# A change to a kernel

A Trainium2 kernel in Tile for eight cores. Each change is traced through the code before it is run; then its result is given, and at the end why.

## The inputs

From the reference program:

~~~python
kernel_name = 'mk_conv_seq_d1_conv_nchw384_r4_a9dfc2'
~~~

The reference program's inputs, by name, type and shape, before any split over the cores:

~~~text
x: bfloat16 [32, 96, 56, 56]
L0_conv_g1: bfloat16 [96]
L0_conv_b1: bfloat16 [96]
L0_conv_w_qkv: bfloat16 [96, 288]
L0_conv_b_qkv: bfloat16 [288]
L0_conv_w_proj: bfloat16 [96, 96]
L0_conv_b_proj: bfloat16 [96]
L0_conv_g2: bfloat16 [96]
L0_conv_b2: bfloat16 [96]
L0_conv_w_fc1: bfloat16 [96, 192]
L0_conv_b_fc1: bfloat16 [192]
L0_conv_w_fc2: bfloat16 [192, 96]
L0_conv_b_fc2: bfloat16 [96]
~~~

## The kernel

This version passes the check below.

~~~python
import numpy as np
import concourse.bass as bass
import concourse.tile as tile
from concourse import mybir
from concourse.libnrt import (
    PhysicalAddress,
    get_dma_mask_from_physical,
    logical_to_physical_core_id,
)
BF = mybir.dt.bfloat16
F32 = mybir.dt.float32
I32 = mybir.dt.int32
ACT = mybir.ActivationFunctionType
ALU = mybir.AluOpType
N_IMG = 4
C = 96
T = 3136
TP = 3584
BT = 392
PRE = "L0_conv_"
def input_shard_spec():
    return {"x": (("core_a", "core_b", "hbm"), None, None, None)}
def _constants():
    eye = np.eye(128, dtype=np.float32)
    center = np.eye(96, dtype=np.float32) - 1.0 / 96.0
    onehot = np.zeros((96, 7), np.float32)
    onehot[:, 3] = 1.0
    hmask = np.zeros((96, 4), np.float32)
    for p in range(96):
        hmask[p, (p // 8) % 4] = 1.0
    mj = np.zeros((96, 3, 64), np.float32)
    mi = np.zeros((96, 3, 4, 49), np.float32)
    reg = np.zeros((3, 49), np.int64)
    for r in range(7):
        for c in range(7):
            reg[0, r * 7 + c] = int(c >= 4)
            reg[1, r * 7 + c] = int(r >= 4)
            reg[2, r * 7 + c] = 2 * int(r >= 4) + int(c >= 4)
    for g in range(3):
        for t in range(3):
            for k in range(4):
                ind = (reg[t] == k).astype(np.float32)
                if not ind.any():
                    continue
                mj[32 * g + k, t, :49] = -100.0 * (1.0 - ind)
                mi[32 * g + k, t, :, :] = ind[None, :]
    return eye, center, onehot, hmask, mj.reshape(96, -1), mi.reshape(96, -1)
def kernel(tc, ins, outs):
    nc = tc.nc
    x_in = ins["x"]
    out = outs[0]
    P = lambda k: ins[PRE + k]
    stage = nc.dram_tensor("stage_in", [7, N_IMG, 2, C, T // 2], BF)
    from contextlib import ExitStack
    with ExitStack() as es:
        es.enter_context(nc.allow_low_precision(reason="bf16 activations"))
        const = es.enter_context(tc.tile_pool(name="const", bufs=1))
        sb = es.enter_context(tc.tile_pool(name="sb", bufs=2))
        dr = es.enter_context(tc.tile_pool(name="dr", bufs=2, space=bass.MemoryType.DRAM))
        psS = es.enter_context(tc.tile_pool(name="psS", bufs=2, space=bass.MemoryType.PSUM))
        psM = es.enter_context(tc.tile_pool(name="psM", bufs=4, space=bass.MemoryType.PSUM))
        def mm_psum(parts=128, cols=512, dt=F32):
            return psM.tile([parts, cols], dt, name="mm", tag="mm")
        xn = []
        for n in range(N_IMG):
            t = sb.tile([C, 56, 56], BF, name="xn")
            nc.sync.dma_start(out=t[:, 0:53, :], in_=x_in[n, :, 3:56, :])
            nc.sync.dma_start(out=t[:, 53:56, :], in_=x_in[n, :, 0:3, :])
            xn.append(t)
        eye, center, onehot, hmask, mj, mi = _constants()
        def const_load(name, arr, dt):
            src = nc.inline_tensor(arr, name=name + "_src")
            t = const.tile(list(arr.shape), dt, name=name)
            nc.gpsimd.dma_start(t[:], src[:])
            return t
        identb = const_load("identb", eye, BF)
        centf = const_load("centf", center, F32)
        oneh = const_load("oneh", onehot, BF)
        hm = const_load("hm", hmask, F32)
        mjt = const_load("mjt", mj, BF)
        mit = const_load("mit", mi, BF)
        def col_load(key, lo, hi):
            t16 = const.tile([hi - lo, 1], BF, name=f"{key}{lo}_h")
            nc.scalar.dma_start(out=t16[:], in_=P(key)[lo:hi].rearrange("(c o) -> c o", o=1))
            t = const.tile([hi - lo, 1], F32, name=f"{key}{lo}_f")
            nc.vector.tensor_copy(out=t[:], in_=t16[:])
            return t16, t
        wqkv_b = const.tile([C, 288], BF, name="wqkv_b")
        nc.scalar.dma_start(out=wqkv_b[:], in_=P("w_qkv")[:, :])
        wp = const.tile([C, C], BF, name="wp")
        nc.scalar.dma_start(out=wp[:], in_=P("w_proj")[:, :])
        w1_b = const.tile([C, 192], BF, name="w1_b")
        nc.scalar.dma_start(out=w1_b[:], in_=P("w_fc1")[:, :])
        w2a = const.tile([128, C], BF, name="w2a")
        nc.scalar.dma_start(out=w2a[:], in_=P("w_fc2")[0:128, :])
        w2b = const.tile([128, 2, C], BF, name="w2b")
        nc.vector.memset(w2b[:], 0.0)
        nc.scalar.dma_start(out=w2b[0:64, 0, :], in_=P("w_fc2")[128:192, :])
        nc.scalar.dma_start(out=w2b[64:128, 1, :], in_=P("w_fc2")[128:192, :])
        g1h, g1 = col_load("g1", 0, 96)
        b1h, b1 = col_load("b1", 0, 96)
        g2h, g2 = col_load("g2", 0, 96)
        b2h, b2 = col_load("b2", 0, 96)
        _, bq = col_load("b_qkv", 0, 96)
        _, bk = col_load("b_qkv", 96, 192)
        _, bv = col_load("b_qkv", 192, 288)
        _, bp = col_load("b_proj", 0, 96)
        _, bf1a = col_load("b_fc1", 0, 128)
        bf1b16 = const.tile([128, 1], BF, name="bf1b16")
        for h in range(2):
            nc.scalar.dma_start(out=bf1b16[64 * h:64 * h + 64, :],
                                in_=P("b_fc1")[128:192].rearrange("(c o) -> c o", o=1))
        _, bf2 = col_load("b_fc2", 0, 96)
        epsc = const.tile([128, 1], F32, name="epsc")
        nc.vector.memset(epsc[:], 1e-5)
        wgf = const.tile([C, 288], F32, name="wgf")
        nc.vector.tensor_scalar(out=wgf[:], in0=wqkv_b[:], scalar1=g1[:], scalar2=None, op0=ALU.mult)
        ps = mm_psum()
        nc.tensor.matmul(ps[0:96, 0:288], lhsT=centf[:], rhs=wgf[:], start=True, stop=True)
        wq = const.tile([C, 96], BF, name="wq")
        nc.vector.tensor_scalar(out=wq[:], in0=ps[0:96, 0:96], scalar1=8 ** -0.5, scalar2=None, op0=ALU.mult)
        wkv = const.tile([C, 192], BF, name="wkv")
        nc.vector.tensor_copy(out=wkv[:], in_=ps[0:96, 96:288])
        w1f = const.tile([C, 192], F32, name="w1f")
        nc.vector.tensor_scalar(out=w1f[:], in0=w1_b[:], scalar1=g2[:], scalar2=None, op0=ALU.mult)
        ps = mm_psum()
        nc.tensor.matmul(ps[0:96, 0:192], lhsT=centf[:], rhs=w1f[:], start=True, stop=True)
        w1 = const.tile([C, 192], BF, name="w1")
        nc.vector.tensor_copy(out=w1[:], in_=ps[0:96, 0:192])
        ps = mm_psum()
        for i in range(3):
            nc.tensor.matmul(ps[0:96, 2 * i:2 * i + 1], lhsT=wqkv_b[:, 96 * i:96 * i + 96], rhs=b1h[:],
                             start=True, stop=True)
        nc.tensor.matmul(ps[0:128, 8:9], lhsT=w1_b[:, 0:128], rhs=b2h[:], start=True, stop=True)
        nc.tensor.matmul(ps[0:64, 10:11], lhsT=w1_b[:, 128:192], rhs=b2h[:], start=True, stop=True)
        nc.tensor.matmul(ps[64:128, 10:11], lhsT=w1_b[:, 128:192], rhs=b2h[:], start=True, stop=True)
        qb = const.tile([C, 1], F32, name="qb")
        nc.vector.tensor_scalar(out=qb[:], in0=ps[0:96, 0:1], scalar1=bq[:], scalar2=8 ** -0.5,
                                op0=ALU.add, op1=ALU.mult)
        kb = const.tile([C, 1], F32, name="kb")
        nc.vector.tensor_scalar(out=kb[:], in0=ps[0:96, 2:3], scalar1=bk[:], scalar2=None, op0=ALU.add)
        vb = const.tile([C, 1], F32, name="vb")
        nc.vector.tensor_scalar(out=vb[:], in0=ps[0:96, 4:5], scalar1=bv[:], scalar2=None, op0=ALU.add)
        fb1a = const.tile([128, 1], F32, name="fb1a")
        nc.vector.tensor_scalar(out=fb1a[:], in0=ps[:, 8:9], scalar1=bf1a[:], scalar2=None, op0=ALU.add)
        fb1b = const.tile([128, 1], F32, name="fb1b")
        nc.vector.tensor_tensor(out=fb1b[:], in0=ps[:, 10:11], in1=bf1b16[:], op=ALU.add)
        wpf = const.tile([C, C], F32, name="wpf")
        nc.vector.tensor_copy(out=wpf[:], in_=wp[:])
        ps = mm_psum()
        nc.tensor.matmul(ps[0:96, 0:1], lhsT=wpf[:], rhs=vb[:], start=True, stop=True)
        pb = const.tile([C, 1], F32, name="pb")
        nc.vector.tensor_scalar(out=pb[:], in0=ps[0:96, 0:1], scalar1=bp[:], scalar2=None, op0=ALU.add)
        NB = 3
        kpads, vbds, pts = [], [], []
        for i in range(NB):
            t = const.tile([C, 8, 64], BF, name=f"kpad{i}")
            nc.gpsimd.memset(t[:], 0.0)
            kpads.append(t)
            t = const.tile([128, 4, 2, 12, 9], BF, name=f"vbd{i}")
            nc.gpsimd.memset(t[:], 0.0)
            nc.gpsimd.memset(t[0:49, :, 0, :, 8:9], 1.0)
            nc.gpsimd.memset(t[64:113, :, 1, :, 8:9], 1.0)
            vbds.append(t)
        NPT = 6
        for i in range(NPT):
            t = const.tile([128, 4 * 196 + 16], BF, name=f"pt{i}")
            nc.gpsimd.memset(t[:, 784:800], 1.0)
            pts.append(t)
        def padded(name, num, cols):
            ts = []
            for i in range(num):
                t = const.tile([C, cols], BF, name=f"{name}{i}")
                nc.gpsimd.memset(t[:, T:cols], 0.0)
                ts.append(t)
            return ts
        xss = padded("xs", 2, T + 16)
        xwp = padded("xw", 3, TP)
        fp = padded("f", 2, TP)
        xs2s = [const.tile([C, T], BF, name=f"xs2_{i}") for i in range(2)]
        qbds = []
        for i in range(2):
            t = const.tile([C, 4, T], BF, name=f"qbd{i}")
            (nc.vector if i == 0 else nc.gpsimd).memset(t[:], 0.0)
            qbds.append(t)
        ones = const.tile([C, 1], BF, name="ones")
        nc.vector.memset(ones[:], 1.0)
        def layernorm(src, dst):
            x2 = sb.tile([C, TP], BF, name="x2")
            nc.vector.tensor_tensor(out=x2[:], in0=src[:], in1=src[:], op=ALU.mult)
            st = mm_psum()
            for part, s in enumerate((src, x2)):
                v = s[:].rearrange("p (a c) -> p c a", c=28)
                for c in range(28):
                    k = part * 28 + c
                    nc.tensor.matmul(st[:, k:k + 1], lhsT=v[:, c, :], rhs=ones[:], start=True, stop=True)
            ms = sb.tile([128, 56], F32, name="ms")
            nc.vector.tensor_scalar(out=ms[:], in0=st[:, 0:56], scalar1=1.0 / 96, scalar2=None, op0=ALU.mult)
            var = sb.tile([128, 28], F32, name="var")
            sq = sb.tile([128, 28], F32, name="sq")
            y = sb.tile([128, 28], F32, name="y")
            nc.vector.tensor_tensor(out=sq[:], in0=ms[:, 0:28], in1=ms[:, 0:28], op=ALU.mult)
            nc.vector.tensor_tensor(out=var[:], in0=ms[:, 28:56], in1=sq[:], op=ALU.subtract)
            nc.vector.tensor_scalar(out=var[:], in0=var[:], scalar1=0.0, scalar2=1e-5, op0=ALU.max, op1=ALU.add)
            nc.vector.tensor_scalar(out=y[:].bitcast(I32), in0=var[:].bitcast(I32), scalar1=1, scalar2=None,
                                    op0=ALU.logical_shift_right)
            nc.vector.tensor_scalar(out=y[:].bitcast(I32), in0=y[:].bitcast(I32), scalar1=-1.0,
                                    scalar2=float(0x5F3759DF), op0=ALU.mult, op1=ALU.add)
            r = sb.tile([128, 28], BF, name="rr")
            for it in range(3):
                nc.vector.tensor_tensor(out=sq[:], in0=y[:], in1=y[:], op=ALU.mult)
                nc.vector.scalar_tensor_tensor(out=sq[:], in0=sq[:], scalar=-0.5, in1=var[:], op0=ALU.mult,
                                               op1=ALU.mult)
                nc.vector.scalar_tensor_tensor(out=(r if it == 2 else y)[:], in0=sq[:], scalar=1.5, in1=y[:],
                                               op0=ALU.add, op1=ALU.mult)
            rd = dr.tile([112, 28], BF, name="rd")
            nc.sync.dma_start(out=rd[:], in_=r[0:112, :])
            rb = sb.tile([C, T], BF, name="rb")
            nc.sync.dma_start(out=rb[:], in_=rd[:].rearrange("a b -> (a b)").partition_broadcast(C))
            yield
            for h in range(2):
                hs = slice(h * 1568, h * 1568 + 1568)
                nc.vector.tensor_tensor(out=dst[:, hs], in0=src[:, hs], in1=rb[:, hs], op=ALU.mult)
                yield
        def permute(n):
            xw = xwp[n % 3]
            d = xw[:, 0:T].rearrange("p (wr wc r c) -> p wr wc r c", wr=8, wc=8, r=7)
            s = xn[n][:].rearrange("p (wr r) c -> p wr r c", r=7)
            for wr in range(8):
                o_ = d[:, wr, 0:7].rearrange("p w r c -> p r w c")
                i_ = s[:, wr, :, 3:52].rearrange("p r (w c) -> p r w c", c=7)
                if n == 0 and wr % 2:
                    nc.vector.tensor_copy(out=o_, in_=i_)
                else:
                    nc.gpsimd.tensor_copy(out=o_, in_=i_)
                if wr % 2:
                    yield
            nc.gpsimd.tensor_copy(out=d[:, :, 7, :, 0:4], in_=s[:, :, :, 52:56])
            nc.gpsimd.tensor_copy(out=d[:, :, 7, :, 4:7], in_=s[:, :, :, 0:3])
            yield
        cnt = {"b": 0, "pt": 0}
        def qproj(n, xs):
            qt = sb.tile([C, T], BF, name="qt")
            for b in range(8):
                ps = mm_psum()
                nc.tensor.matmul(ps[0:96, 0:BT], lhsT=wq[:], rhs=xs[:, b * BT:b * BT + BT], start=True, stop=True)
                nc.vector.tensor_scalar(out=qt[:, b * BT:(b + 1) * BT], in0=ps[0:96, 0:BT], scalar1=qb[:],
                                        scalar2=None, op0=ALU.add)
                if b % 4 == 3:
                    hs = slice((b - 3) * BT, (b + 1) * BT)
                    for r in range(4):
                        for g in range(3):
                            rows = slice(32 * g + 8 * r, 32 * g + 8 * r + 8)
                            nc.sync.dma_start(out=qbds[n % 2][rows, r, hs], in_=qt[rows, hs])
                    yield
        def band(n, wr):
            xw, xs, f, qbd = xwp[n % 3], xss[n % 2], fp[n % 2], qbds[n % 2]
            t0 = wr * BT
            kp = kpads[cnt["b"] % NB]
            vbd = vbds[cnt["b"] % NB]
            cnt["b"] += 1
            ps = mm_psum()
            nc.tensor.matmul(ps[0:96, 0:BT], lhsT=wkv[:, 0:96], rhs=xs[:, t0:t0 + BT], start=True, stop=True)
            nc.vector.tensor_copy(out=kp[:, :, 0:49], in_=ps[0:96, 0:BT].rearrange("p (w j) -> p w j", j=49))
            ps = mm_psum()
            wins = [[(dp * 4 + y), (dp * 4 + 2 + y)] for dp in range(2) for y in range(2)]
            for pr in range(4):
                for w in range(2):
                    win = wins[pr][w]
                    nc.tensor.matmul(ps[64 * w:64 * w + 64, 96 * pr:96 * pr + 96],
                                     lhsT=xs[:, t0 + win * 49:t0 + win * 49 + 64], rhs=wkv[:, 96:192],
                                     start=True, stop=True)
            for w in range(2):
                s = slice(64 * w, 64 * w + 49)
                (nc.vector.tensor_copy if w else nc.scalar.copy)(out=vbd[s, :, w, :, 0:8],
                                      in_=ps[s, 0:384].rearrange("p (a h d) -> p a h d", a=4, h=12))
            ptg = []
            for g in range(3):
                S = psS.tile([128, 2, 512], F32, name="S")
                gs = slice(32 * g, 32 * g + 32)
                for pr in range(4):
                    for w in range(2):
                        win = wins[pr][w]
                        o = S[64 * w:64 * w + 64, pr // 2, (pr % 2) * 196:(pr % 2) * 196 + 196]
                        mt = (1 if wr == 7 else -1) if win < 7 else (2 if wr == 7 else 0)
                        nc.tensor.matmul(o, lhsT=kp[gs, win, :],
                                         rhs=qbd[gs, :, t0 + win * 49:t0 + win * 49 + 49],
                                         start=True, stop=(mt < 0))
                        if mt >= 0:
                            nc.tensor.matmul(o, lhsT=mjt[gs, mt * 64:mt * 64 + 64],
                                             rhs=mit[gs, mt * 196:mt * 196 + 196], start=False, stop=True)
                pt = pts[cnt["pt"] % NPT]
                cnt["pt"] += 1
                nc.scalar.activation(out=pt[:, 0:784].rearrange("p (a c) -> p a c", a=2), in_=S[:, :, 0:392],
                                     func=ACT.Exp)
                ptg.append(pt)
            ps = mm_psum()
            ov = ps[:, 0:432].rearrange("p (a w h e) -> p a w h e", a=2, w=2, h=12)
            for dp in range(2):
                for h in range(12):
                    for y in range(2):
                        pr = dp * 2 + y
                        c0 = pr * 196 + (h % 4) * 49
                        nc.tensor.matmul(ov[64 * y:64 * y + 64, dp, :, h, :],
                                         lhsT=ptg[h // 4][:, c0:c0 + 64], rhs=vbd[:, pr, :, h, :],
                                         start=True, stop=True)
            rs = sb.tile([128, 48], F32, name="rs", bufs=3)
            o2 = ps[:, 0:432].rearrange("p (b e) -> p b e", e=9)
            nc.vector.reciprocal(out=rs[:].rearrange("p (b o) -> p b o", o=1), in_=o2[:, :, 8:9])
            on = sb.tile([128, 4, 96], BF, name="on", bufs=3)
            nc.vector.tensor_tensor(out=on[:].rearrange("p a (h d) -> p (a h) d", d=8), in0=o2[:, :, 0:8],
                                    in1=rs[:].rearrange("p (b o) -> p b o", o=1).to_broadcast([128, 48, 8]),
                                    op=ALU.mult)
            pt_ = mm_psum(128, 512, BF)
            for a in range(4):
                nc.tensor.transpose(pt_[0:96, 128 * a:128 * a + 128], on[:, a, :], identb[:])
            ot = sb.tile([C, BT], BF, name="ot", bufs=3)
            nc.scalar.copy(out=ot[:].rearrange("p (w i) -> p w i", i=49),
                                  in_=pt_[0:96, :].rearrange("p (w i) -> p w i", i=64)[:, :, 0:49])
            ps = mm_psum()
            nc.tensor.matmul(ps[0:96, 0:BT], lhsT=wp[:], rhs=ot[:], start=True, stop=True)
            nc.vector.scalar_tensor_tensor(out=f[:, t0:t0 + BT], in0=ps[0:96, 0:BT], scalar=pb[:],
                                           in1=xw[:, t0:t0 + BT], op0=ALU.add, op1=ALU.add)
        def ln2(n):
            yield from layernorm(fp[n % 2], xs2s[n % 2])
        def mlp(n):
            f, xs2 = fp[n % 2], xs2s[n % 2]
            for half in range(2):
                ow = sb.tile([C, 28, 56], BF, name="ow")
                for bp2 in range(2):
                    t0 = half * 1568 + bp2 * 784
                    hb = mm_psum()
                    h1s = []
                    for k in range(2):
                        ha = mm_psum()
                        nc.tensor.matmul(ha[:, 0:BT], lhsT=w1[:, 0:128], rhs=xs2[:, t0 + k * BT:t0 + k * BT + BT],
                                         start=True, stop=True)
                        nc.tensor.matmul(hb[64 * k:64 * k + 64, 0:BT], lhsT=w1[:, 128:192],
                                         rhs=xs2[:, t0 + k * BT:t0 + k * BT + BT], start=True, stop=True)
                        h1 = sb.tile([128, BT], BF, name="h1", bufs=4)
                        nc.scalar.activation(out=h1[:], in_=ha[:, 0:BT], func=ACT.Gelu, bias=fb1a[:])
                        h1s.append(h1)
                    h2 = sb.tile([128, BT], BF, name="h2", bufs=2)
                    nc.scalar.activation(out=h2[:], in_=hb[:, 0:BT], func=ACT.Gelu, bias=fb1b[:])
                    for k in range(2):
                        tt = t0 + k * BT
                        ps = mm_psum()
                        nc.tensor.matmul(ps[0:96, 0:BT], lhsT=w2a[:], rhs=h1s[k][:], start=True, stop=False)
                        nc.tensor.matmul(ps[0:96, 0:BT], lhsT=w2b[:, k, :], rhs=h2[:], start=False, stop=True)
                        o = sb.tile([C, BT], BF, name="o", bufs=3)
                        nc.vector.scalar_tensor_tensor(out=o[:], in0=ps[0:96, 0:BT], scalar=bf2[:],
                                                       in1=f[:, tt:tt + BT], op0=ALU.add, op1=ALU.add)
                        lr = (bp2 * 2 + k) * 7
                        d = ow[:, lr:lr + 7, :]
                        s = o[:].rearrange("p (w r c) -> p r w c", w=8, r=7)
                        nc.gpsimd.tensor_copy(out=d[:, :, 3:52].rearrange("p r (w c) -> p r w c", c=7),
                                              in_=s[:, :, 0:7, :])
                        nc.gpsimd.tensor_copy(out=d[:, :, 52:56], in_=s[:, :, 7, 0:4])
                        nc.gpsimd.tensor_copy(out=d[:, :, 0:3], in_=s[:, :, 7, 4:7])
                yield n, half, ow
        groups = [list(range(8))]
        tcc = es.enter_context(tc.collective(replica_groups=groups, shared_outs=[stage[:]], sems=2 * N_IMG))
        def rows_out(imgs, half):
            if half == 0:
                return [((0, 28), (3, 31))]
            return [((0, 25), (31, 56)), ((25, 28), (0, 3))]
        def emit_out(n, half, ow):
            ch = n * 2 + half
            if ow is not None:
                for (a0, a1), (i0, i1) in rows_out(n, half):
                    nc.sync.dma_start(out=out[n, :, i0:i1, :], in_=ow[:, a0:a1, :])
            for arm in tc.SwitchCoreId([mybir.EngineType.Pool, mybir.EngineType.SP], n=256):
                rank = arm.logical % 8
                base = arm.logical - rank
                phys = [logical_to_physical_core_id(base + r, arm.node_id_4) for r in range(8)]
                pa = PhysicalAddress.from_phys(phys[0], node_id=arm.node_id_4)
                if rank:
                    if ow is not None:
                        tcc.remote_dma(stage[rank - 1, n, half], ow[:].rearrange("p a b -> p (a b)"),
                                       remote_sem=tcc.sems[ch], pid=pa.pnc, routing_id=pa.rid,
                                       dma_engine_mask=get_dma_mask_from_physical(phys[rank], phys[0]))
                elif ch > 0:
                    if ch == 1:
                        tcc.wait_entry_barrier(synchronizes=[stage[:]])
                    pn, ph = divmod(ch - 1, 2)
                    inc = sum(bin(get_dma_mask_from_physical(phys[r], phys[0])).count("1") for r in range(1, 8))
                    tcc.wait_inc(tcc.sems[ch - 1], inc, acquire=[stage[:, pn, ph]])
                    for (a0, a1), (i0, i1) in rows_out(pn, ph):
                        dst = out[:, :, i0:i1, :].rearrange("(r m) c a b -> m c r (a b)", m=4)[pn, :, 1:8, :]
                        src = stage[:, pn, ph, :, a0 * 56:a1 * 56].rearrange("r c t -> c r t")
                        nc.sync.dma_start(out=dst, in_=src)
        def prep(n):
            yield from permute(n)
            yield from layernorm(xwp[n % 3], xss[n % 2])
            yield from qproj(n, xss[n % 2])
        def drain(g):
            for _ in g:
                pass
        def step(g, k=1):
            for _ in range(k):
                next(g, None)
        with tc.manual_schedule(engines={mybir.EngineType.Activation}):
            drain(prep(0))
            for n in range(N_IMG + 1):
                nxt = prep(n + 1) if n + 1 < N_IMG else iter(())
                l2 = ln2(n - 1) if n else iter(())
                for b in range(8):
                    if n < N_IMG:
                        band(n, b)
                    if b == 0:
                        step(l2)
                    if b == 2:
                        drain(l2)
                    if b == 3 and n:
                        for item in mlp(n - 1):
                            emit_out(*item)
                    step(nxt, 2)
                drain(nxt)
            emit_out(N_IMG, 0, None)
~~~

## The check

Each version is built for the chip and then run in the instruction-level simulator with its race detector on. The run must end, and the outputs must be finite and agree with the reference within bounds. A version can fail by a data race, a semaphore race, a deadlock, NaN or inf, wrong values, a read of memory that it has not written, or a refusal by the build. The simulator fills memory that was never written with NaN and refuses most reads of bytes that still belong to an earlier tile. Tile gives a tile its slot at its first write; tiles of one tag take their slots in the order in which the code first writes them, while other ready work may be reordered; a deadlock over slots is found when the kernel is built. The race detector takes semaphore waits and drains, with what follows from them, as order. Queue order serves between TensorE's matmuls and transposes, except in the row-tile case below; on another engine it does not order a compute instruction's write after an earlier compute instruction's read, whatever the distance. It also counts as data races, when nothing orders them, two engines on one PSUM bank and 32-partition quadrant, reads included; two matmuls from different row tiles of one tiling mode into one bank and quadrant; and two Pool instructions in which different Q7 cores both read or both write the same 16 partitions, the cores being counted from each operand's start partition. A wait on an engine's compute instruction covers its earlier compute instructions. Most reads of SBUF or PSUM bytes last written under another tensor's name are refused, padding included.

## Change 1, to the kernel above

~~~diff
--- before.py
+++ after.py
@@ -15,7 +15,7 @@
 N_IMG = 4
 C = 96
 T = 3136
-TP = 3584
+HP = 1792
 BT = 392
 PRE = "L0_conv_"
 def input_shard_spec():
@@ -167,16 +167,20 @@
             t = const.tile([128, 4 * 196 + 16], BF, name=f"pt{i}")
             nc.gpsimd.memset(t[:, 784:800], 1.0)
             pts.append(t)
-        def padded(name, num, cols):
+        xss = []
+        for i in range(2):
+            t = const.tile([C, T + 16], BF, name=f"xs{i}")
+            nc.gpsimd.memset(t[:, T:T + 16], 0.0)
+            xss.append(t)
+        def padded(name, num):
             ts = []
             for i in range(num):
-                t = const.tile([C, cols], BF, name=f"{name}{i}")
-                nc.gpsimd.memset(t[:, T:cols], 0.0)
+                t = const.tile([C, 2, HP], BF, name=f"{name}{i}")
+                nc.gpsimd.memset(t[:, :, 1568:HP], 0.0)
                 ts.append(t)
             return ts
-        xss = padded("xs", 2, T + 16)
-        xwp = padded("xw", 3, TP)
-        fp = padded("f", 2, TP)
+        xwp = padded("xw", 3)
+        fp = padded("f", 2)
         xs2s = [const.tile([C, T], BF, name=f"xs2_{i}") for i in range(2)]
         qbds = []
         for i in range(2):
@@ -185,49 +189,58 @@
             qbds.append(t)
         ones = const.tile([C, 1], BF, name="ones")
         nc.vector.memset(ones[:], 1.0)
-        def layernorm(src, dst):
-            x2 = sb.tile([C, TP], BF, name="x2")
-            nc.vector.tensor_tensor(out=x2[:], in0=src[:], in1=src[:], op=ALU.mult)
+        def layernorm(src, dst, halves):
+            nh = len(halves)
+            nc_ = 14 * nh
+            h0 = halves[0]
+            x2 = sb.tile([C, nh, HP], BF, name=f"x2{nh}", bufs=3 - nh)
+            for k in range(nh):
+                nc.vector.tensor_tensor(out=x2[:, k], in0=src[:, h0 + k], in1=src[:, h0 + k], op=ALU.mult)
+                yield
             st = mm_psum()
-            for part, s in enumerate((src, x2)):
-                v = s[:].rearrange("p (a c) -> p c a", c=28)
-                for c in range(28):
-                    k = part * 28 + c
-                    nc.tensor.matmul(st[:, k:k + 1], lhsT=v[:, c, :], rhs=ones[:], start=True, stop=True)
+            for part, sv in enumerate((src[:, h0:h0 + nh], x2[:])):
+                for k in range(nh):
+                    v = sv[:, k].rearrange("p (a c) -> p c a", c=14)
+                    for c in range(14):
+                        col = part * nc_ + k * 14 + c
+                        nc.tensor.matmul(st[:, col:col + 1], lhsT=v[:, c, :], rhs=ones[:], start=True, stop=True)
             ms = sb.tile([128, 56], F32, name="ms")
-            nc.vector.tensor_scalar(out=ms[:], in0=st[:, 0:56], scalar1=1.0 / 96, scalar2=None, op0=ALU.mult)
-            var = sb.tile([128, 28], F32, name="var")
-            sq = sb.tile([128, 28], F32, name="sq")
-            y = sb.tile([128, 28], F32, name="y")
-            nc.vector.tensor_tensor(out=sq[:], in0=ms[:, 0:28], in1=ms[:, 0:28], op=ALU.mult)
-            nc.vector.tensor_tensor(out=var[:], in0=ms[:, 28:56], in1=sq[:], op=ALU.subtract)
-            nc.vector.tensor_scalar(out=var[:], in0=var[:], scalar1=0.0, scalar2=1e-5, op0=ALU.max, op1=ALU.add)
-            nc.vector.tensor_scalar(out=y[:].bitcast(I32), in0=var[:].bitcast(I32), scalar1=1, scalar2=None,
+            nc.vector.tensor_scalar(out=ms[:, 0:2 * nc_], in0=st[:, 0:2 * nc_], scalar1=1.0 / 96, scalar2=None,
+                                    op0=ALU.mult)
+            yield
+            var = sb.tile([128, 28], F32, name="var")[:, 0:nc_]
+            sq = sb.tile([128, 28], F32, name="sq")[:, 0:nc_]
+            y = sb.tile([128, 28], F32, name="y")[:, 0:nc_]
+            r = sb.tile([128, 28], BF, name="rr")[:, 0:nc_]
+            nc.vector.tensor_tensor(out=sq, in0=ms[:, 0:nc_], in1=ms[:, 0:nc_], op=ALU.mult)
+            nc.vector.tensor_tensor(out=var, in0=ms[:, nc_:2 * nc_], in1=sq, op=ALU.subtract)
+            nc.vector.tensor_scalar(out=var, in0=var, scalar1=0.0, scalar2=1e-5, op0=ALU.max, op1=ALU.add)
+            nc.vector.tensor_scalar(out=y.bitcast(I32), in0=var.bitcast(I32), scalar1=1, scalar2=None,
                                     op0=ALU.logical_shift_right)
-            nc.vector.tensor_scalar(out=y[:].bitcast(I32), in0=y[:].bitcast(I32), scalar1=-1.0,
+            nc.vector.tensor_scalar(out=y.bitcast(I32), in0=y.bitcast(I32), scalar1=-1.0,
                                     scalar2=float(0x5F3759DF), op0=ALU.mult, op1=ALU.add)
-            r = sb.tile([128, 28], BF, name="rr")
             for it in range(3):
-                nc.vector.tensor_tensor(out=sq[:], in0=y[:], in1=y[:], op=ALU.mult)
-                nc.vector.scalar_tensor_tensor(out=sq[:], in0=sq[:], scalar=-0.5, in1=var[:], op0=ALU.mult,
-                                               op1=ALU.mult)
-                nc.vector.scalar_tensor_tensor(out=(r if it == 2 else y)[:], in0=sq[:], scalar=1.5, in1=y[:],
+                nc.vector.tensor_tensor(out=sq, in0=y, in1=y, op=ALU.mult)
+                nc.vector.scalar_tensor_tensor(out=sq, in0=sq, scalar=-0.5, in1=var, op0=ALU.mult, op1=ALU.mult)
+                nc.vector.scalar_tensor_tensor(out=r if it == 2 else y, in0=sq, scalar=1.5, in1=y,
                                                op0=ALU.add, op1=ALU.mult)
-            rd = dr.tile([112, 28], BF, name="rd")
-            nc.sync.dma_start(out=rd[:], in_=r[0:112, :])
-            rb = sb.tile([C, T], BF, name="rb")
-            nc.sync.dma_start(out=rb[:], in_=rd[:].rearrange("a b -> (a b)").partition_broadcast(C))
-            yield
-            for h in range(2):
-                hs = slice(h * 1568, h * 1568 + 1568)
-                nc.vector.tensor_tensor(out=dst[:, hs], in0=src[:, hs], in1=rb[:, hs], op=ALU.mult)
+            rd = dr.tile([nh, 112, 14], BF, name=f"rd{nh}")
+            nc.sync.dma_start(out=rd[:].rearrange("h p c -> p h c"),
+                              in_=r[0:112].rearrange("p (h c) -> p h c", h=nh))
+            rb = sb.tile([C, nh, 1568], BF, name=f"rb{nh}", bufs=3 - nh)
+            nc.sync.dma_start(out=rb[:], in_=rd[:].rearrange("h p c -> (h p c)").partition_broadcast(C))
+            yield
+            yield
+            for k in range(nh):
+                q = slice((h0 + k) * 1568, (h0 + k) * 1568 + 1568)
+                nc.vector.tensor_tensor(out=dst[:, q], in0=src[:, h0 + k, 0:1568], in1=rb[:, k], op=ALU.mult)
                 yield
         def permute(n):
             xw = xwp[n % 3]
-            d = xw[:, 0:T].rearrange("p (wr wc r c) -> p wr wc r c", wr=8, wc=8, r=7)
+            ds = [xw[:, h, 0:1568].rearrange("p (wr wc r c) -> p wr wc r c", wr=4, wc=8, r=7) for h in range(2)]
             s = xn[n][:].rearrange("p (wr r) c -> p wr r c", r=7)
             for wr in range(8):
-                o_ = d[:, wr, 0:7].rearrange("p w r c -> p r w c")
+                o_ = ds[wr // 4][:, wr % 4, 0:7].rearrange("p w r c -> p r w c")
                 i_ = s[:, wr, :, 3:52].rearrange("p r (w c) -> p r w c", c=7)
                 if n == 0 and wr % 2:
                     nc.vector.tensor_copy(out=o_, in_=i_)
@@ -235,129 +248,145 @@
                     nc.gpsimd.tensor_copy(out=o_, in_=i_)
                 if wr % 2:
                     yield
-            nc.gpsimd.tensor_copy(out=d[:, :, 7, :, 0:4], in_=s[:, :, :, 52:56])
-            nc.gpsimd.tensor_copy(out=d[:, :, 7, :, 4:7], in_=s[:, :, :, 0:3])
+            for h in range(2):
+                nc.gpsimd.tensor_copy(out=ds[h][:, :, 7, :, 0:4], in_=s[:, 4 * h:4 * h + 4, :, 52:56])
+                nc.gpsimd.tensor_copy(out=ds[h][:, :, 7, :, 4:7], in_=s[:, 4 * h:4 * h + 4, :, 0:3])
             yield
         cnt = {"b": 0, "pt": 0}
         def qproj(n, xs):
-            qt = sb.tile([C, T], BF, name="qt")
+            qt = sb.tile([C, T], BF, name="qt", bufs=1)
             for b in range(8):
                 ps = mm_psum()
                 nc.tensor.matmul(ps[0:96, 0:BT], lhsT=wq[:], rhs=xs[:, b * BT:b * BT + BT], start=True, stop=True)
-                nc.vector.tensor_scalar(out=qt[:, b * BT:(b + 1) * BT], in0=ps[0:96, 0:BT], scalar1=qb[:],
-                                        scalar2=None, op0=ALU.add)
+                nc.scalar.activation(out=qt[:, b * BT:(b + 1) * BT], in_=ps[0:96, 0:BT], func=ACT.Identity,
+                                     bias=qb[:])
                 if b % 4 == 3:
                     hs = slice((b - 3) * BT, (b + 1) * BT)
                     for r in range(4):
                         for g in range(3):
                             rows = slice(32 * g + 8 * r, 32 * g + 8 * r + 8)
                             nc.sync.dma_start(out=qbds[n % 2][rows, r, hs], in_=qt[rows, hs])
-                    yield
-        def band(n, wr):
-            xw, xs, f, qbd = xwp[n % 3], xss[n % 2], fp[n % 2], qbds[n % 2]
-            t0 = wr * BT
-            kp = kpads[cnt["b"] % NB]
-            vbd = vbds[cnt["b"] % NB]
-            cnt["b"] += 1
+                yield
+        WINS = [[(dp * 4 + y), (dp * 4 + 2 + y)] for dp in range(2) for y in range(2)]
+        kps, vs, ops, ons, ots, ptg = {}, {}, {}, {}, {}, {}
+        def kv(i):
+            n, wr = divmod(i, 8)
+            xs, t0 = xss[n % 2], wr * BT
+            kp, vbd = kpads[i % NB], vbds[i % NB]
             ps = mm_psum()
             nc.tensor.matmul(ps[0:96, 0:BT], lhsT=wkv[:, 0:96], rhs=xs[:, t0:t0 + BT], start=True, stop=True)
             nc.vector.tensor_copy(out=kp[:, :, 0:49], in_=ps[0:96, 0:BT].rearrange("p (w j) -> p w j", j=49))
             ps = mm_psum()
-            wins = [[(dp * 4 + y), (dp * 4 + 2 + y)] for dp in range(2) for y in range(2)]
             for pr in range(4):
                 for w in range(2):
-                    win = wins[pr][w]
+                    win = WINS[pr][w]
                     nc.tensor.matmul(ps[64 * w:64 * w + 64, 96 * pr:96 * pr + 96],
                                      lhsT=xs[:, t0 + win * 49:t0 + win * 49 + 64], rhs=wkv[:, 96:192],
                                      start=True, stop=True)
             for w in range(2):
                 s = slice(64 * w, 64 * w + 49)
-                (nc.vector.tensor_copy if w else nc.scalar.copy)(out=vbd[s, :, w, :, 0:8],
-                                      in_=ps[s, 0:384].rearrange("p (a h d) -> p a h d", a=4, h=12))
-            ptg = []
-            for g in range(3):
-                S = psS.tile([128, 2, 512], F32, name="S")
-                gs = slice(32 * g, 32 * g + 32)
-                for pr in range(4):
-                    for w in range(2):
-                        win = wins[pr][w]
-                        o = S[64 * w:64 * w + 64, pr // 2, (pr % 2) * 196:(pr % 2) * 196 + 196]
-                        mt = (1 if wr == 7 else -1) if win < 7 else (2 if wr == 7 else 0)
-                        nc.tensor.matmul(o, lhsT=kp[gs, win, :],
-                                         rhs=qbd[gs, :, t0 + win * 49:t0 + win * 49 + 49],
-                                         start=True, stop=(mt < 0))
-                        if mt >= 0:
-                            nc.tensor.matmul(o, lhsT=mjt[gs, mt * 64:mt * 64 + 64],
-                                             rhs=mit[gs, mt * 196:mt * 196 + 196], start=False, stop=True)
-                pt = pts[cnt["pt"] % NPT]
-                cnt["pt"] += 1
-                nc.scalar.activation(out=pt[:, 0:784].rearrange("p (a c) -> p a c", a=2), in_=S[:, :, 0:392],
-                                     func=ACT.Exp)
-                ptg.append(pt)
-            ps = mm_psum()
-            ov = ps[:, 0:432].rearrange("p (a w h e) -> p a w h e", a=2, w=2, h=12)
+                (nc.vector.tensor_copy if w else nc.scalar.copy)(
+                    out=vbd[s, :, w, :, 0:8], in_=ps[s, 0:384].rearrange("p (a h d) -> p a h d", a=4, h=12))
+        def scores(i, g):
+            n, wr = divmod(i, 8)
+            qbd, t0, kp = qbds[n % 2], wr * BT, kpads[i % NB]
+            S = psS.tile([128, 2, 512], F32, name="S")
+            gs = slice(32 * g, 32 * g + 32)
+            for pr in range(4):
+                for w in range(2):
+                    win = WINS[pr][w]
+                    o = S[64 * w:64 * w + 64, pr // 2, (pr % 2) * 196:(pr % 2) * 196 + 196]
+                    mt = (1 if wr == 7 else -1) if win < 7 else (2 if wr == 7 else 0)
+                    nc.tensor.matmul(o, lhsT=kp[gs, win, :], rhs=qbd[gs, :, t0 + win * 49:t0 + win * 49 + 49],
+                                     start=True, stop=(mt < 0))
+                    if mt >= 0:
+                        nc.tensor.matmul(o, lhsT=mjt[gs, mt * 64:mt * 64 + 64],
+                                         rhs=mit[gs, mt * 196:mt * 196 + 196], start=False, stop=True)
+            pt = pts[(3 * i + g) % NPT]
+            nc.scalar.activation(out=pt[:, 0:784].rearrange("p (a c) -> p a c", a=2), in_=S[:, :, 0:392],
+                                 func=ACT.Exp)
+            ptg[i, g] = pt
+        def pv(i, g):
+            if g == 0:
+                ops[i] = mm_psum()
+            ov = ops[i][:, 0:432].rearrange("p (a w h e) -> p a w h e", a=2, w=2, h=12)
             for dp in range(2):
-                for h in range(12):
+                for h in range(4 * g, 4 * g + 4):
                     for y in range(2):
                         pr = dp * 2 + y
                         c0 = pr * 196 + (h % 4) * 49
-                        nc.tensor.matmul(ov[64 * y:64 * y + 64, dp, :, h, :],
-                                         lhsT=ptg[h // 4][:, c0:c0 + 64], rhs=vbd[:, pr, :, h, :],
-                                         start=True, stop=True)
+                        nc.tensor.matmul(ov[64 * y:64 * y + 64, dp, :, h, :], lhsT=ptg[i, g][:, c0:c0 + 64],
+                                         rhs=vbds[i % NB][:, pr, :, h, :], start=True, stop=True)
+        def norm(i):
+            o2 = ops.pop(i)[:, 0:432].rearrange("p (b e) -> p b e", e=9)
             rs = sb.tile([128, 48], F32, name="rs", bufs=3)
-            o2 = ps[:, 0:432].rearrange("p (b e) -> p b e", e=9)
             nc.vector.reciprocal(out=rs[:].rearrange("p (b o) -> p b o", o=1), in_=o2[:, :, 8:9])
             on = sb.tile([128, 4, 96], BF, name="on", bufs=3)
             nc.vector.tensor_tensor(out=on[:].rearrange("p a (h d) -> p (a h) d", d=8), in0=o2[:, :, 0:8],
                                     in1=rs[:].rearrange("p (b o) -> p b o", o=1).to_broadcast([128, 48, 8]),
                                     op=ALU.mult)
+            ons[i] = on
+        def transp(i):
             pt_ = mm_psum(128, 512, BF)
+            on = ons.pop(i)
             for a in range(4):
                 nc.tensor.transpose(pt_[0:96, 128 * a:128 * a + 128], on[:, a, :], identb[:])
             ot = sb.tile([C, BT], BF, name="ot", bufs=3)
             nc.scalar.copy(out=ot[:].rearrange("p (w i) -> p w i", i=49),
-                                  in_=pt_[0:96, :].rearrange("p (w i) -> p w i", i=64)[:, :, 0:49])
+                           in_=pt_[0:96, :].rearrange("p (w i) -> p w i", i=64)[:, :, 0:49])
+            ots[i] = ot
+        def proj(i):
+            n, wr = divmod(i, 8)
+            hs = (wr // 4, slice(wr % 4 * BT, wr % 4 * BT + BT))
             ps = mm_psum()
-            nc.tensor.matmul(ps[0:96, 0:BT], lhsT=wp[:], rhs=ot[:], start=True, stop=True)
-            nc.vector.scalar_tensor_tensor(out=f[:, t0:t0 + BT], in0=ps[0:96, 0:BT], scalar=pb[:],
-                                           in1=xw[:, t0:t0 + BT], op0=ALU.add, op1=ALU.add)
-        def ln2(n):
-            yield from layernorm(fp[n % 2], xs2s[n % 2])
-        def mlp(n):
+            nc.tensor.matmul(ps[0:96, 0:BT], lhsT=wp[:], rhs=ots.pop(i)[:], start=True, stop=True)
+            nc.vector.scalar_tensor_tensor(out=fp[n % 2][:, hs[0], hs[1]], in0=ps[0:96, 0:BT], scalar=pb[:],
+                                           in1=xwp[n % 3][:, hs[0], hs[1]], op0=ALU.add, op1=ALU.add)
+        def ln2(n, half):
+            yield from layernorm(fp[n % 2], xs2s[n % 2], [half])
+        def mlp(n, half):
             f, xs2 = fp[n % 2], xs2s[n % 2]
-            for half in range(2):
-                ow = sb.tile([C, 28, 56], BF, name="ow")
-                for bp2 in range(2):
-                    t0 = half * 1568 + bp2 * 784
-                    hb = mm_psum()
-                    h1s = []
-                    for k in range(2):
-                        ha = mm_psum()
-                        nc.tensor.matmul(ha[:, 0:BT], lhsT=w1[:, 0:128], rhs=xs2[:, t0 + k * BT:t0 + k * BT + BT],
-                                         start=True, stop=True)
-                        nc.tensor.matmul(hb[64 * k:64 * k + 64, 0:BT], lhsT=w1[:, 128:192],
-                                         rhs=xs2[:, t0 + k * BT:t0 + k * BT + BT], start=True, stop=True)
-                        h1 = sb.tile([128, BT], BF, name="h1", bufs=4)
-                        nc.scalar.activation(out=h1[:], in_=ha[:, 0:BT], func=ACT.Gelu, bias=fb1a[:])
-                        h1s.append(h1)
-                    h2 = sb.tile([128, BT], BF, name="h2", bufs=2)
-                    nc.scalar.activation(out=h2[:], in_=hb[:, 0:BT], func=ACT.Gelu, bias=fb1b[:])
-                    for k in range(2):
-                        tt = t0 + k * BT
-                        ps = mm_psum()
-                        nc.tensor.matmul(ps[0:96, 0:BT], lhsT=w2a[:], rhs=h1s[k][:], start=True, stop=False)
-                        nc.tensor.matmul(ps[0:96, 0:BT], lhsT=w2b[:, k, :], rhs=h2[:], start=False, stop=True)
-                        o = sb.tile([C, BT], BF, name="o", bufs=3)
-                        nc.vector.scalar_tensor_tensor(out=o[:], in0=ps[0:96, 0:BT], scalar=bf2[:],
-                                                       in1=f[:, tt:tt + BT], op0=ALU.add, op1=ALU.add)
-                        lr = (bp2 * 2 + k) * 7
-                        d = ow[:, lr:lr + 7, :]
-                        s = o[:].rearrange("p (w r c) -> p r w c", w=8, r=7)
-                        nc.gpsimd.tensor_copy(out=d[:, :, 3:52].rearrange("p r (w c) -> p r w c", c=7),
-                                              in_=s[:, :, 0:7, :])
-                        nc.gpsimd.tensor_copy(out=d[:, :, 52:56], in_=s[:, :, 7, 0:4])
-                        nc.gpsimd.tensor_copy(out=d[:, :, 0:3], in_=s[:, :, 7, 4:7])
-                yield n, half, ow
+            ow = sb.tile([C, 28, 56], BF, name="ow")
+            h1s, h2s = {}, {}
+            def up(bp2):
+                t0 = half * 1568 + bp2 * 784
+                hb = mm_psum()
+                for k in range(2):
+                    ha = mm_psum()
+                    nc.tensor.matmul(ha[:, 0:BT], lhsT=w1[:, 0:128], rhs=xs2[:, t0 + k * BT:t0 + k * BT + BT],
+                                     start=True, stop=True)
+                    nc.tensor.matmul(hb[64 * k:64 * k + 64, 0:BT], lhsT=w1[:, 128:192],
+                                     rhs=xs2[:, t0 + k * BT:t0 + k * BT + BT], start=True, stop=True)
+                    h1 = sb.tile([128, BT], BF, name="h1", bufs=4)
+                    nc.scalar.activation(out=h1[:], in_=ha[:, 0:BT], func=ACT.Gelu, bias=fb1a[:])
+                    h1s[bp2, k] = h1
+                h2 = sb.tile([128, BT], BF, name="h2", bufs=2)
+                nc.scalar.activation(out=h2[:], in_=hb[:, 0:BT], func=ACT.Gelu, bias=fb1b[:])
+                h2s[bp2] = h2
+            def down(bp2):
+                for k in range(2):
+                    tt = bp2 * 784 + k * BT
+                    ps = mm_psum()
+                    nc.tensor.matmul(ps[0:96, 0:BT], lhsT=w2a[:], rhs=h1s[bp2, k][:], start=True, stop=False)
+                    nc.tensor.matmul(ps[0:96, 0:BT], lhsT=w2b[:, k, :], rhs=h2s[bp2][:], start=False, stop=True)
+                    o = sb.tile([C, BT], BF, name="o", bufs=3)
+                    nc.vector.scalar_tensor_tensor(out=o[:], in0=ps[0:96, 0:BT], scalar=bf2[:],
+                                                   in1=f[:, half, tt:tt + BT], op0=ALU.add, op1=ALU.add)
+                    lr = (bp2 * 2 + k) * 7
+                    d = ow[:, lr:lr + 7, :]
+                    sv = o[:].rearrange("p (w r c) -> p r w c", w=8, r=7)
+                    nc.gpsimd.tensor_copy(out=d[:, :, 3:52].rearrange("p r (w c) -> p r w c", c=7),
+                                          in_=sv[:, :, 0:7, :])
+                    nc.gpsimd.tensor_copy(out=d[:, :, 52:56], in_=sv[:, :, 7, 0:4])
+                    nc.gpsimd.tensor_copy(out=d[:, :, 0:3], in_=sv[:, :, 7, 4:7])
+            up(0)
+            yield
+            up(1)
+            yield
+            down(0)
+            yield
+            down(1)
+            emit_out(n, half, ow)
         groups = [list(range(8))]
         tcc = es.enter_context(tc.collective(replica_groups=groups, shared_outs=[stage[:]], sems=2 * N_IMG))
         def rows_out(imgs, half):
@@ -390,8 +419,7 @@
                         src = stage[:, pn, ph, :, a0 * 56:a1 * 56].rearrange("r c t -> c r t")
                         nc.sync.dma_start(out=dst, in_=src)
         def prep(n):
-            yield from permute(n)
-            yield from layernorm(xwp[n % 3], xss[n % 2])
+            yield from layernorm(xwp[n % 3], xss[n % 2], [0, 1])
             yield from qproj(n, xss[n % 2])
         def drain(g):
             for _ in g:
@@ -399,21 +427,56 @@
         def step(g, k=1):
             for _ in range(k):
                 next(g, None)
-        with tc.manual_schedule(engines={mybir.EngineType.Activation}):
+        NBAND = 8 * N_IMG
+        prev_half = []
+        def slot(i, extra):
+            live = i < NBAND
+            if live:
+                scores(i, 0)
+            if i:
+                pv(i - 1, 2)
+                norm(i - 1)
+            if i + 1 < NBAND:
+                kv(i + 1)
+            if live:
+                scores(i, 1)
+            extra()
+            if i:
+                transp(i - 1)
+            if live:
+                pv(i, 0)
+                scores(i, 2)
+            extra()
+            if i:
+                proj(i - 1)
+            if live:
+                pv(i, 1)
+        with tc.manual_schedule(engines={mybir.EngineType.Activation, mybir.EngineType.PE, mybir.EngineType.DVE}):
+            drain(permute(0))
             drain(prep(0))
-            for n in range(N_IMG + 1):
-                nxt = prep(n + 1) if n + 1 < N_IMG else iter(())
-                l2 = ln2(n - 1) if n else iter(())
-                for b in range(8):
-                    if n < N_IMG:
-                        band(n, b)
-                    if b == 0:
-                        step(l2)
-                    if b == 2:
-                        drain(l2)
-                    if b == 3 and n:
-                        for item in mlp(n - 1):
-                            emit_out(*item)
-                    step(nxt, 2)
-                drain(nxt)
+            drain(permute(1))
+            kv(0)
+            nxt = iter(())
+            lns = iter(())
+            for i in range(NBAND + 1):
+                n, b = divmod(i, 8)
+                if b == 0 and n + 1 < N_IMG:
+                    nxt = prep(n + 1)
+                if b == 1 and n + 2 < N_IMG:
+                    drain(permute(n + 2))
+                lns = ln2(n, 0) if b == 5 else ln2(n - 1, 1) if b == 1 and n else lns
+                def extra():
+                    step(nxt)
+                    step(lns)
+                slot(i, extra)
+                if b == 7 and n < N_IMG:
+                    drain(nxt)
+                if b == 4 and n:
+                    drain(lns)
+                    drain(mlp(n - 1, 1))
+                if b == 7 and n < N_IMG:
+                    drain(lns)
+                    drain(mlp(n, 0))
+            drain(ln2(N_IMG - 1, 1))
+            drain(mlp(N_IMG - 1, 1))
             emit_out(N_IMG, 0, None)
~~~

### Trace

1. The diff in its order.
 - `TP` becomes `HP = 1792`. `xwp` and `fp` become `[C, 2, HP]`, and `xss` is built apart.
 - `layernorm` takes `halves`, with new tags `x2{nh}`, `rd{nh}`, `rb{nh}`, more yields, and sliced `var`, `sq`, `y`, `rr`.
 - `permute` writes two half views.
 - `qproj` has `qt` at `bufs=1`, moves the bias add to ScalarE, and yields per band.
 - `band` splits into `kv`, `scores`, `pv`, `norm`, `transp`, `proj`.
 - `mlp` works per half, with `up` and `down`, and calls `emit_out` itself.
 - The main loop becomes slots, with PE and DVE order also manual.

2. Token layout. A half is 4 rows of windows × 392 = 1568 tokens. `ds[h]` splits 1568 as 4·8·7·7. The wrap copies match as [96,4,7,4] and [96,4,7,3]. `proj` writes `(wr // 4, wr % 4 * BT)`, so band 5 goes to half 1, columns 392:784. `mlp` reads `f[:, half, tt:tt+BT]` with `tt = bp2*784 + k*BT`, and `xs2` at `half*1568 + ...`. The two views agree.

3. Statistics. `"p (a c) -> p c a", c=14` gives a=128, and 1568/14 = 112 rows are real. With nh=2, `nc_` = 28: sums fill columns 0..27 and squares 28..55. With nh=1 they are 0..13 and 14..27. `ms` is read only in `0:2*nc_`, which is written. Columns 1568:1792 of `src` come from the Pool memset under the same tensor name, and no later write touches them. `x2[:, k]` is written over the full `HP`. Nothing unwritten is read, and rows 112..127 have variance 1e-5.

4. The broadcast. `rd[h,p,c]` receives `r[p, h*14+c]`, so flattening (h p c) gives token order. `rb[:]` is [96,2,1568] (or [96,1,1568]) against a source of [96,3136] (or [96,1568]). Would this be refused? Element counts and order are equal per partition, and the printed lines show no shape check. Some risk stays with the builder here. The DRAM write `"h p c -> p h c"` matches `[112, nh, 14]`.

5. Does `prep(n+1)` finish in time? There are two steps per slot.
 - Steps 1 and 2 are squares, 3 is statistics, 4 the chain and DMAs, 5 idle, 6 and 7 write `xss`, 8 to 15 are `qproj` b=0..7.
 - `xss[(n+1)%2]` is complete in slot b=3, and `kv(8(n+1))` is issued in slot b=7.
 - `qproj` b=7 is step 15, in the first `extra` of slot 7. `drain(nxt)` follows, then `scores(8(n+1),0)`.
 Every reader is traced after its writer, so a dependency is recorded.

6. Buffers overwritten early? `xss[(n+1)%2]` was last read by `kv(8n-1)` in slot 8n-2. `xwp[(n+2)%3]` equals `xwp[(n-1)%3]`, last read by `proj(8n-1)` in slot 8n, and `permute(n+2)` comes after slot 8n+1. `permute(3)` runs at i=9 and `prep(3)` starts at i=16. `kpads[(i+1)%3]` last served scores of i-2. `vbds[(i+1)%3]` last served `pv(i-2,2)` in slot i-1. `pts[(3i+g)%6]` was last read by `pv(i-2,g)`, traced before. All are ordinary WAR edges.

7. Second norm. `ln2(n,0)` begins at b=5, after `proj(8n+3)` in slot 8n+4. `ln2(n-1,1)` begins at b=1, after `proj(8n-1)` in slot 8n. Each is drained before its `mlp`, at b=7 and b=4, and before `lns` is replaced. At i=32 slot 32 runs only `pv(31,2)`, `norm`, `transp`, `proj`; then `ln2(3,1)` and `mlp(3,1)`.

8. PSUM slots and deadlock. `psS` takes 2×2 banks and `psM` 4, eight in all. `ops[i]` is written first in `pv(i,0)` and closed by `norm(i)` in slot i+1. During `up`, the live tiles are `ops[i]`, `ha`, `hb`, `ha`: four, and each further tile waits for a gelu traced earlier. `st` opens and closes inside one step. `kv`, `transp` and `proj` each reuse slots whose readers were traced earlier. Two S slots: `scores(i,2)` waits for the exp of `scores(i,0)`. No manual engine waits on an instruction later in the code.

9. Other tags under two live generators. `ms` has two slots and each generator holds one at most. `var`, `sq`, `y`, `rr` have no yield in their chain. `x22` and `rb2` have one slot, used only by `prep`, one image at a time. `h1` needs four, for `up(0)` and `up(1)`, and has four; `h2` two of two. `qt` at one slot waits for the previous image's DMAs. `o` waits for Pool copies, which wait for `ow`, which waits for an earlier chunk's DMAs. No cycle shows.

10. PSUM flags. The Trainium skill's PSUM page says a `first_mm` matmul clears the bits of its bank and quadrants. Accumulating pairs are in `scores` (`start=False` directly after its start) and `down`. PE is in code order, so nothing falls between them. `pv` groups are single matmuls, so clearing between g=0,1,2 spoils no sum. Row tiles 32g each get their own S, and a reused S has an exp wait between.

11. Engine legality. ScalarE `Identity` reads PSUM and writes SBUF bf16, with `qb` [96,1] as bias; the result is the former add. Pool touches only SBUF, and the new memsets start at partition 0 like their neighbours. SBUF use falls by one `qt` (6272 bytes); `x2` and `rb` totals stay at 14336 and 12544.

12. Collective order. `emit_out` runs (0,0) at i=7, (0,1) at 12, (1,0) at 15, ..., (3,0) at 31, (3,1) last, then `emit_out(4,0,None)`. `ch` rises 0..8, so each `tcc.sems[ch-1]` wait follows its sends as before. Only rank 0 waits on chunks, so no cross-core cycle arises.

13. Weighing. No ordering, index or slot fault was found. The riskiest new access is `kv(i+1)` at b=7 reading the next image's `xss`; it is closed by `dst[:, q]` being written in steps 6 and 7, by slot 3. What remains is a builder objection to the `rb` DMA shapes or to three manual engines. The forecast is a pass.

Verdict before the run: it passes the check (chance of passing: 80 in 100).

### Result

The version passed the check.

## Why change 1 passed

A near version deadlocked:

~~~text
concourse.bass_interp.DeadlockException: Deadlock detected!
Tile x2_2003 (needed by I-2004, InstTensorTensor from kernel.py::197) is waiting for a slot of tag 'x2' (without tag= or offset=, a tile's tag is its name) of pool 'sb' (bufs=1); all of that tag's slots are held by x2_1865.
Tile mm_2119 (needed by I-2120, InstMatmult from kernel.py::275) is waiting for a slot of tag 'mm' (without tag= or offset=, a tile's tag is its name) of pool 'psM' (bufs=4); all of that tag's slots are held by mm_1988, mm_2012, mm_2054, mm_2069.
If the tiles on a line above must be live at the same time, raise bufs= for their tag or give some of them another tag.
[cut]
~~~

From that version to this one (the hunks that bear on the fault; 7 others are left out):

~~~diff
--- before.py
+++ after.py
@@ -187,25 +191,22 @@
         nc.vector.memset(ones[:], 1.0)
         def layernorm(src, dst, halves):
-            h0, nc_ = halves[0], 14 * len(halves)
-            c0 = h0 * 1568
-            ntok = 112 * nc_
-            w = 128 * nc_
-            x2 = sb.tile([C, TP], BF, name="x2", bufs=1)
-            for k in range(len(halves)):
-                q = slice(c0 + k * (w // len(halves)), c0 + (k + 1) * (w // len(halves)))
-                o = slice(q.start - c0, q.stop - c0)
-                nc.vector.tensor_tensor(out=x2[:, o], in0=src[:, q], in1=src[:, q], op=ALU.mult)
+            nh = len(halves)
+            nc_ = 14 * nh
+            h0 = halves[0]
+            x2 = sb.tile([C, nh, HP], BF, name=f"x2{nh}", bufs=3 - nh)
+            for k in range(nh):
+                nc.vector.tensor_tensor(out=x2[:, k], in0=src[:, h0 + k], in1=src[:, h0 + k], op=ALU.mult)
                 yield
             st = mm_psum()
-            for part, sv in enumerate((src[:, c0:c0 + w], x2[:, 0:w])):
-                v = sv.rearrange("p (a c) -> p c a", c=nc_)
-                for c in range(nc_):
-                    k = part * nc_ + c
-                    nc.tensor.matmul(st[:, k:k + 1], lhsT=v[:, c, :], rhs=ones[:], start=True, stop=True)
-                    if c % 14 == 13:
-                        yield
+            for part, sv in enumerate((src[:, h0:h0 + nh], x2[:])):
+                for k in range(nh):
+                    v = sv[:, k].rearrange("p (a c) -> p c a", c=14)
+                    for c in range(14):
+                        col = part * nc_ + k * 14 + c
+                        nc.tensor.matmul(st[:, col:col + 1], lhsT=v[:, c, :], rhs=ones[:], start=True, stop=True)
             ms = sb.tile([128, 56], F32, name="ms")
             nc.vector.tensor_scalar(out=ms[:, 0:2 * nc_], in0=st[:, 0:2 * nc_], scalar1=1.0 / 96, scalar2=None,
                                     op0=ALU.mult)
+            yield
             var = sb.tile([128, 28], F32, name="var")[:, 0:nc_]
             sq = sb.tile([128, 28], F32, name="sq")[:, 0:nc_]
~~~

The easiest place to break is `layernorm`, which two generators now run interleaved: in iteration b=1, `ln2(n-1,1)` starts while `prep(n+1)` is part-way through. PE and DVE follow code order.

The near version had one `x2` slot (`bufs=1`) for both and yielded inside the statistics (`if c % 14 == 13: yield`). In the first `extra` of b=1 (first at i=9, recounted), prep's third step issues 14 mean matmuls. Ids 1989 to 2002 fit these, so mm_1988 is likely prep's `st`. The `ln2` square I-2004 then needs x2_2003, while x2_1865 still awaits prep's fifth and sixth steps in slot 10. DVE stops there. PE reaches I-2120 ahead of those two steps in code order, with all four `mm` slots held by tiles that likely need DVE work behind I-2004. PE therefore never reaches the matmuls that would free x2_1865.

The passing code gives each caller its own tag (`name=f"x2{nh}", bufs=3 - nh`). It also issues every statistics matmul and the `ms` copy out of `st` before the next `yield`, so prep's `x22` has had its last reader, and `st` its only one, before the `ln2` square is traced. Whether either edit alone suffices is not run. Slots being given at first write, in code order, is the checker's stated rule; the message names the tags.

On a chip. No chip run of this version is shown, and a pass in the simulator leaves that open.

The trace in hindsight. Steps 8 and 9 decided it: "`st` opens and closes inside one step" and "`x22` and `rb2` have one slot, used only by `prep`" are the two protections whose lack deadlocked the near version. Step 9 did not name `x21`, the tag of the `ln2` squares; it has two slots and the `ln2` calls run one after another.

Step 6 is false in "`permute(n+2)` comes after slot 8n+1": `drain(permute(n + 2))` runs before `slot(i, extra)` at i = 8n+1, so it falls between slots 8n and 8n+1. Its conclusion stands, as `proj(8n-1)` is in slot 8n.

The pass settles step 4's doubt about the [96,2,1568] destination against a flat source, and step 13's about three manually ordered engines.

To carry over. When generators that share a tile tag are interleaved on engines kept in code order, check at each `yield` which slots stay held and whether their last reader is traced before the other generator's first write of that tag.
